# A change to a kernel

A Trainium2 kernel in raw Bass. Each change is traced through the code before it is run; then its result is given, and at the end why.

## The inputs

From the reference program:

~~~python
kernel_name = 'mk_vit_tower_d1_tok_img768_r4_e5d518'
~~~

The reference program's inputs, by name, type and shape:

~~~text
x: float32 [16, 2, 128, 128]
L0_tok_proj_w: float32 [192, 512]
L0_tok_proj_b: float32 [192]
L0_tok_pos_emb: float32 [1, 64, 192]
L0_attn_in_proj_w: float32 [768, 192]
L0_attn_conv_w: float32 [384, 1, 4]
L0_attn_conv_b: float32 [384]
L0_attn_x_proj_w: float32 [80, 384]
L0_attn_dt_proj_w: float32 [384, 48]
L0_attn_dt_proj_b: float32 [384]
L0_attn_A_log: float32 [384, 16]
L0_attn_D: float32 [384]
L0_attn_out_proj_w: float32 [192, 384]
L0_attn_alpha: float32 [384]
L0_attn_feature_gating: float32 [384]
L0_ffn_gate_w: float32 [8, 192]
L0_ffn_w1: float32 [8, 512, 192]
L0_ffn_w2: float32 [8, 192, 512]
L0_ffn_w3: float32 [8, 512, 192]
L0_ffn_ws1: float32 [512, 192]
L0_ffn_ws2: float32 [192, 512]
L0_ffn_ws3: float32 [512, 192]
~~~

## The kernel

This version passes the check below. Parts that the changes do not touch are left out, as marked.

~~~python
import numpy as np
import concourse.bass as bass
import concourse.mybir as mybir
from concourse.alu_op_type import AluOpType as ALU
from contextlib import ExitStack
F32 = mybir.dt.float32
F32R = mybir.dt.float32r
I32 = mybir.dt.int32
U32 = mybir.dt.uint32
ACT = mybir.ActivationFunctionType
AX = mybir.AxisListType
B, C_IN, IMG, PATCH = 16, 2, 128, 16
S = (IMG // PATCH) ** 2
D = 192
DA, DB = 128, D - 128
PD = C_IN * PATCH * PATCH
PK = PD // 128
T = B * S
TT = T // 128
G = 2
GT = T // G
GB = B // G
TPG = TT // G
I = 384
IC = I // 128
N = 16
# ... lines 27 to 29 left out
NB = N // NQ
PAIRS = TPG // 2
SLICES = NB * PAIRS
UNIT = 2 * NQ * 128
# ... lines 34 to 39 stand in the diff
HC = HID // 128
SLOT_TILES = (2 * T + E * 127) // 128
TILES = TT + SLOT_TILES
ROW = 2 * DA + 4
FIRST_EXPERT, WEIGHT, TOKEN = 2 * DA, 2 * DA + 1, 2 * DA + 3
# ... lines 45 to 47 left out
def program(nc, xT_d, projT_d, projb_d, pos_d, inT_d, par_d, xpT_d, dtT_d, outT_d, gateT_d, w13T_d, w2T_d, out_d):
    ctx = ExitStack()
    with ctx:
        def sb(name, shape, dt=F32):
            return ctx.enter_context(nc.sbuf_tensor(name, shape, dt))
        def sem(name):
            return ctx.enter_context(nc.semaphore(name))
        c_d = nc.dram_tensor("c_scratch", [G, NB, TPG, NQ, 128], F32).ap()
        rows_d = nc.dram_tensor("rows_scratch", [SLOT_TILES * 128, ROW], F32).ap()
        front_at = -(-nc.sbuf_base // 32) * 32
        sb("front_memory", [128, 3584])
        at = [front_at]
        def place(name, shape, dt=F32):
            size = -(-4 * int(np.prod(shape[1:])) // 32) * 32
            t = nc.alloc_sbuf_tensor_at(name, shape, dt, offset=at[0])
            at[0] += size
            return t
# ... lines 65 to 68 left out
        dtT = place("dtT", [R, I])
        posb = place("posb", [128, D])
# ... lines 71 to 77 stand in the diff
        sb("late_memory", [128, LATE])
        at[0] = late_at
        steps_and_inputs = place("dt_uT", [128, G, 2, IC, GT])
# ... lines 81 to 90 left out
        at[0] = late_at
        w13 = place("w13", [128, E + 1, 3, 2 * HID], F32R)
        assert at[0] == w13_end
        w13_raw = []
        for e in range(E + 1):
            at[0] = late_at + 4 * W13 * e + 4 * 2 * HID
# ... lines 97 to 103 stand in the diff
        te = place("te", [128, SLOT_TILES], I32)
        info = place("info", [128, SLOT_TILES, ROW - 2 * DA])
# ... lines 106 to 113 left out
        outT = sb("outT", [128, IC, D])
# ... lines 115 to 117 left out
        ones = sb("ones", [128, 128])
        before = sb("before", [128, 128])
        iota_i = sb("iota_i", [128, SLOT_TILES], I32)
# ... lines 121 to 126 stand in the diff
        mv = sb("mv", [128, TT, 2])
        veps = sb("veps", [128, TT])
        rstd = sb("rstd", [128, TT])
        xnT = sb("xnT", [128, 2, T])
# ... lines 131 to 138 stand in the diff
        ixf = place("ixf", [128, 2, TT])
        hot = place("hot", [128, 2, TT, E])
        mcum = place("mcum", [128, E, TT + 1])
# ... lines 142 to 153 left out
        sg = sb("sg", [128, G, IC, GT])
        msum = sb("msum", [128, E, TT + 1])
        same_expert = sb("same_expert", [128, E, TT + 1])
        token_i = sb("token_i", [128, TT + 1], I32)
        at[0] = sg_at
# ... lines 159 to 166 left out
        ps = ctx.enter_context(nc.psum_tensor("ps", [128, 8, 512], F32))
# ... lines 168 to 173 left out
        ld_w2s = sem("ld_w2s")
        raw_ld = [sem(f"raw_ld{v}") for v in range(2 * (E + 1))]
        high_ok = sem("high_ok")
        low_ok = sem("low_ok")
# ... lines 178 to 181 left out
        consts_ok = sem("consts_ok")
        patch_mm = sem("patch_mm")
        h0_ok = sem("h0_ok")
        aggr_ok = sem("aggr_ok")
        rstd_ok = sem("rstd_ok")
        xn_ok = sem("xn_ok")
        ends_ok = sem("ends_ok")
        xn_tr = sem("xn_tr")
        xnT_ok = sem("xnT_ok")
        in_mm = sem("in_mm")
        pads_ok = sem("pads_ok")
        hidden_ok = sem("hidden_ok")
# ... lines 194 to 217 left out
        dbu_mm = sem("dbu_mm")
        scan_ok = sem("scan_ok")
        cs_ok = sem("cs_ok")
        nsum_mm = sem("nsum_mm")
        yT_ok = sem("yT_ok")
        ysum_mm = sem("ysum_mm")
        y_ok = sem("y_ok")
        op_mm = sem("op_mm")
        h1_ok = sem("h1_ok")
        zero_ok = sem("zero_ok")
# ... lines 228 to 233 stand in the diff
        rank_mm = sem("rank_mm")
# ... lines 235 to 239 left out
        x_high_ok = sem("x_high_ok")
        x_low_ok = sem("x_low_ok")
        up_a = sem("up_a")
        up_c = sem("up_c")
        sa_ok = sem("sa_ok")
        hm_ok = sem("hm_ok")
# ... lines 246 to 252 left out
        token_ok = sem("token_ok")
# ... lines 254 to 261 stand in the diff
        def of_unit(n):
            return n // (IC * SLICES), n // SLICES % IC, n % SLICES
# ... lines 264 to 267 left out
        def yT(z):
# ... lines 269 to 317 stand in the diff
                    step(j * 2 + s, s % 2, False)
            for s in range(TILES - 2, TILES + 1):
                step(s, s % 2, True)
        @block.sync
        def _(sp):
            xT_v = xT_d.rearrange("(k p) t -> p k t", p=128)
            for t in range(TPG):
                sp.dma_start(xT[:, :, 128 * t:128 * (t + 1)], xT_v[:, :, 128 * t:128 * (t + 1)]).then_inc(ld_x[t], 16)
            sp.dma_start(xT[:, :, GT:T], xT_v[:, :, GT:T]).then_inc(ld_x[TPG], 16)
            def load_half(v):
                e, half = HALVES[v]
                if half == 0:
                    sp.dma_start(w13_raw[e][:, 0, :], w13T_d[e, 0:DA, :]).then_inc(raw_ld[v], 16)
                else:
                    for rows in (slice(0, DB), slice(DB, 128)):
                        sp.dma_start(w13_raw[e][rows, 1, :], w13T_d[e, DA:D, :]).then_inc(raw_ld[v], 16)
# ... lines 334 to 354 left out
            def load_w2(e):
                sp.dma_start(w2[:, e, :].rearrange("p (c d) -> p c d", c=HC),
                             w2T_d[e].rearrange("(c p) d -> p c d", p=128)).then_inc(ld_w2 if e else ld_w2s, 16)
            LAST = UNITS - SLICES
            sp.wait_ge(dbu_mm, IC * SLICES)
            sp.wait_ge(u_ok, G * IC)
            for v in range(IN_SCAN):
                load_half(v)
# ... lines 363 to 394 stand in the diff
            def store_shared(n):
                sp.wait_ge(ysb_ok, n + 1)
                sp.dma_start(sum_v[n], ysb[:, n % 2, :]).then_inc(y_st[n % 2], 16)
# ... lines 398 to 400 left out
            sp.wait_ge(scat_st, 16 * 2 * TT)
# ... lines 402 to 413 left out
            sp.wait_ge(sum_st, 16 * SLOT_TILES)
# ... lines 415 to 420 stand in the diff
            g, i, s = of_unit(n)
            pool.wait_ge(scan_ok, n + 1)
            if i == 0 and s % PAIRS == 0:
                pool.wait_ge(c_ld[s // PAIRS], 16 * (g + 1))
            pool.tensor_tensor(states[:, n % SLOTS, :], states[:, n % SLOTS, :], c_all[:, s, :],
                               ALU.mult).then_inc(cs_ok, 1)
        def inputs_of(eng, g, i):
            eng.wait_ge(dt_ok, IC * g + i + 1)
            end = dt[:, g, i, S - 1::S]
# ... lines 430 to 433 left out
        def _(pool):
            link = [0]
            def chain(ins):
                link[0] += 1
                ins.then_inc(pool_c, 1)
                pool.wait_ge(pool_c, link[0])
# ... lines 440 to 463 left out
            for n in range(UNITS):
# ... lines 465 to 467 left out
                if n in (36, 38):
                    pool.wait_ge(cs_ok, n + 1)
                    low_part(pool, (n - 36) // 2)
                    pool.wait_ge(low_ok, (n - 34) // 2)
# ... lines 472 to 484 stand in the diff
                    pool.indirect_dma_start(
                        out=rows_d, out_offset=bass.IndirectOffsetOnAxis(ap=pos_i[:, k, t:t + 1], axis=0),
                        in_=xn[:, t, :], in_offset=None).then_inc(scat_st, 16)
            def add_result(n, s, r):
                pool.tensor_copy(token_r[:, r:r + 1], token[:, n]).then_inc(token_ok, 1)
                pool.wait_ge(ysb_ok, s + 1)
                wait(pool, sum_st, s * 16 + 16 * -TT)
# ... lines 492 to 502 left out
                    add_result(bass.ds(j * 2 + n, 1), j * 2 + (n + TT), n % 2)
# ... lines 504 to 512 stand in the diff
        def _(act):
            link = [0]
            def chain(ins):
                link[0] += 1
                ins.then_inc(act_c, 1)
                act.wait_ge(act_c, link[0])
# ... lines 519 to 531 left out
            for z in range(0, SLOT_TILES, 4):
                end = min(z + 4, SLOT_TILES)
# ... lines 534 to 590 left out
            def y_transposed(z):
                act.wait_ge(nsum_mm, SLICES * (z + 1))
                if z >= 2:
                    act.wait_ge(ysum_mm, z - 1)
                act.activation(yT(z), summed_banks(z), ACT.Copy).then_inc(yT_ok, 1)
# ... lines 596 to 624 left out
            for k in range(4, G * IC * NB):
# ... lines 626 to 646 left out
                if k == 18:
                    act.wait_ge(dbu_mm, IC * SLICES)
                    for v in range(IN_SCAN):
                        high_part(act, v)
                if k == 18:
                    act.wait_ge(hidden_ok, 4 * IC)
                    act.activation(sg[:, 1, :, :], sg[:, 1, :, :], ACT.Silu).then_inc(hidden_ok, 1)
# ... lines 654 to 665 stand in the diff
                act.activation(xs_high[:, r, :, :], source, ACT.Copy).then_inc(x_high_ok, 1)
            def silu(s, r):
                act.wait_ge(up_a, s + 1)
                wait(act, hm_ok, s - 1)
                act.activation(sa[:, r, :], ps[:, r, :], ACT.Silu).then_inc(sa_ok, 1)
            def h_copy(s, r):
                act.wait_ge(hm_tr, s + 1)
# ... lines 673 to 688 stand in the diff
            link = [0]
            def chain(ins):
                link[0] += 1
                ins.then_inc(dve_c, 1)
                dve.wait_ge(dve_c, link[0])
# ... lines 694 to 696 left out
            def moments(g, added):
                tiles = range(TPG * g, TPG * (g + 1))
# ... lines 699 to 703 left out
            def summed_rows(g, add, added, last_norm=None):
                tiles = range(TPG * g, TPG * (g + 1))
                for t in tiles:
                    add(t)
                    if t > tiles[0]:
                        statistics(t - 1, added)
                    if last_norm and t == tiles[last_norm[1]]:
                        normed(last_norm[0])
                moments(g, added)
            def normed(n):
                dve.wait_ge(rstd_ok, n + 1)
                for t in range(TPG * (n % G), TPG * (n % G) + TPG):
                    dve.tensor_scalar(xn[:, t, 0:D], h0[:, t, :], mv[:, t, 0:1], rstd[:, t:t + 1],
                                      ALU.subtract, ALU.mult).then_inc(xn_ok, 1)
                if n >= G:
                    dve.wait_ge(xn_ok, TPG * (n + 1))
                    tiles = slice(TPG * (n % G), TPG * (n % G) + TPG)
                    dve.tensor_copy(xn[:, tiles, D:2 * DA], xn[:, tiles, DA:D]).then_inc(ends_ok, 1)
# ... lines 722 to 777 left out
            def scanned(n):
# ... lines 779 to 782 left out
                dve.tensor_tensor_scan(
                    states[:, n % SLOTS, :], decays[:, n // PAIRS % DBUF, n % PAIRS, :, :, :].rearrange("p q n s -> p (q n s)"),
                    unit_banks(n).rearrange("p b n -> p (b n)"), 0.0, ALU.mult, ALU.add).then_inc(scan_ok, 1)
            def gated_sum(z):
                g, i = z // IC, z % IC
                dve.wait_ge(ysum_mm, z + 1)
                dve.wait_ge(gate_ok, g + 1)
                dve.tensor_tensor(sg[:, g, i, :], ps[:, YBANK, :], sg[:, g, i, :], ALU.mult).then_inc(y_ok, 1)
# ... lines 791 to 796 stand in the diff
                if n in (2, 4):
# ... lines 798 to 800 left out
                if n == 8:
# ... lines 802 to 808 stand in the diff
                if n in (35, 37, 39):
# ... lines 810 to 838 stand in the diff
                    hot[:, :, :, :].rearrange("p k t e -> p (k t) e"),
                    iota[:, 0:E].unsqueeze(1).to_broadcast([128, 2 * TT, E]),
                    ixf[:, :, :].rearrange("p k t -> p (k t)").unsqueeze(2).to_broadcast([128, 2 * TT, E]),
                    ALU.is_equal))
                chain(dve.tensor_tensor(msum[:, :, 1:].rearrange("p e t -> p t e"), hot[:, 0, :, :], hot[:, 1, :, :],
                                        ALU.add))
                dve.tensor_tensor_scan(mcum[:, :, :].rearrange("p e t -> p (e t)"),
                                       same_expert[:, :, :].rearrange("p e t -> p (e t)"),
# ... lines 847 to 860 stand in the diff
                dve.tensor_copy(rank[:, :, :], ranks[:, :, 0:TT].rearrange("p e t -> p t e"))
                chain(dve.tensor_copy(cnt[:, :], ranks[:, :, TT]))
                gt_v = gt[:, :].rearrange("p (e k) -> p e k", k=TT)
                chain(dve.tensor_tensor(gt_v, cnt[:, :].unsqueeze(2).to_broadcast([128, E, TT]),
                                        steps[:, :].unsqueeze(1).to_broadcast([128, E, TT]), ALU.is_gt))
                chain(dve.tensor_reduce(ntile[:, :], gt_v, AX.X, ALU.add))
                chain(dve.tensor_tensor_scan(tend[:, :], ones[:, 0:E], ntile[:, :], 0.0, ALU.mult, ALU.add))
                chain(dve.tensor_tensor(base[:, :], tend[:, :], ntile[:, :], ALU.subtract))
            def slots():
                chain(dve.tensor_scalar(base[:, :], base[:, :], 128.0, None, ALU.mult))
                chain(dve.tensor_tensor(rank[:, :, :], rank[:, :, :],
                                        base[:, :].unsqueeze(1).to_broadcast([128, TT, E]), ALU.add))
                for k in range(2):
                    last = dve.tensor_tensor(hot[:, k, :, :], hot[:, k, :, :], rank[:, :, :], ALU.mult)
                chain(last)
                chain(dve.tensor_reduce(posf[:, :, :], hot[:, :, :, :], AX.X, ALU.add))
                dve.tensor_copy(pos_i[:, :, :], posf[:, :, :]).then_inc(pos_ok, 1)
            def tile_experts():
                chain(dve.tensor_tensor(tcmp[:, :, :], iota[:, :].unsqueeze(2).to_broadcast([128, SLOT_TILES, E]),
                                        tend[:, :].unsqueeze(1).to_broadcast([128, SLOT_TILES, E]), ALU.is_ge))
                chain(dve.tensor_reduce(tef[:, :], tcmp[:, :, :], AX.X, ALU.add))
                chain(dve.tensor_scalar(tef[:, :], tef[:, :], float(E - 1), None, ALU.min))
                dve.tensor_copy(te[:, :], tef[:, :]).then_inc(te_ok, 1)
            def slot_weights():
# ... lines 885 to 893 left out
                dve.tensor_tensor(weight[:, :], chosen[:, 0, :], chosen[:, 1, :], ALU.add).then_inc(slots_ok, 1)
                dve.wait_ge(slots_ok, 1)
                for r in range(2):
                    dve.wait_ge(y_st[r], 16 * TT // 2)
# ... lines 898 to 904 stand in the diff
                                  ALU.subtract).then_inc(x_low_ok, 1)
            def gated(s, r):
                dve.wait_ge(up_c, s + 1)
                dve.wait_ge(sa_ok, s + 1)
                dve.tensor_tensor(hm[:, r, :], ps[:, 2 + r, :], sa[:, r, :], ALU.mult).then_inc(hm_ok, 1)
            def result(s, r):
                dve.wait_ge(down_mm, s + 1)
                if isinstance(s, int) and s < TT:
                    wait(dve, y_st[r], 16 * (s // 2))
                    dve.tensor_tensor(ysb[:, r, :], ps[:, 6 + r, 0:D], h0[:, s, :], ALU.add).then_inc(ysb_ok, 1)
                    return
                if not isinstance(s, int) or s >= TT + 2:
                    dve.wait_ge(sum_st, s * 16 + -16 * (TT + 1))
                n = slice(s - TT, s - TT + 1) if isinstance(s, int) else bass.ds(s + -TT, 1)
# ... lines 919 to 931 stand in the diff
            def transposes(n):
                g = n % G
# ... lines 934 to 942 stand in the diff
                if n >= G:
                    pe.wait_ge(ends_ok, n - G + 1)
                for q in range(TPG):
                    last = pe.transpose(ps[0:end, banks[1], 128 * q:128 * (q + 1)], xn[:, TPG * g + q, DA:DA + end],
                                        ident[:, :])
                last.then_inc(xn_tr, 1)
# ... lines 949 to 978 left out
            def b_transposes(g):
                pe.wait_ge(ssm_ok, g + 1)
                rows = slice(ROW_B, ROW_B + N)
# ... lines 982 to 1048 left out
            def summed(n):
                z, s = n // SLICES, n % SLICES
                pe.wait_ge(cs_ok, n + 1)
                if s == 0:
                    if z >= 2:
                        pe.wait_ge(yT_ok, z - 1)
                    else:
                        pe.wait_ge(uT_ok, 1) if z == 0 else pe.wait_ge(hidden_ok, 2 * IC + 1)
                for q in range(2):
                    t = 2 * (s % PAIRS) + q
                    for c in range(NQ):
                        at_state = (q * NQ + c) * 128
                        last = pe.matmul(summed_banks(z)[:, 128 * t:128 * (t + 1)],
                                         states[:, n % SLOTS, at_state:at_state + 128], ident[:, :],
# ... lines 1063 to 1091 stand in the diff
                if n in (34, 36, 38, 40):
                    output((n - 34) // 2)
# ... lines 1094 to 1105 left out
                if n in (26, 28, 30):
                    if n == 26:
# ... lines 1108 to 1121 stand in the diff
            def x_transposes(s, r):
                if isinstance(s, int) and s < TT:
                    return
                pe.wait_ge(xs_ld[r], s * 8 + (16 - 8 * r - 8 * TT))
                pe.wait_ge(x_low_ok, s)
                pe.transpose(ps[:, 4, 0:128], xs[:, r, 0:DA], ident[:, :])
                pe.transpose(ps[:, 4, 128:256], xs[:, r, DA:], ident[:, :]).then_inc(xs_tr, 1)
            def expert(weights, s):
                if isinstance(s, int) and s < TT:
# ... lines 1131 to 1150 stand in the diff
                for c in range(HC):
                    last = pe.transpose(ps[:, 5, 128 * c:128 * (c + 1)], hm[:, r, 128 * c:128 * (c + 1)], ident[:, :])
                last.then_inc(hm_tr, 1)
# ... lines 1154 to 1161 stand in the diff
                for c in range(HC):
# ... lines 1163 to 1193 stand in the diff
           L0_attn_x_proj_w, L0_attn_dt_proj_w, L0_attn_dt_proj_b, L0_attn_A_log, L0_attn_D, L0_attn_out_proj_w,
# ... lines 1195 to 1229 left out
~~~

## The check

Each version is built for the chip and then run in the instruction-level simulator with its race detector on. The run must end, and the outputs must be finite and agree with the reference within bounds. A version can fail by a data race, a semaphore race, a deadlock, NaN or inf, wrong values, a read of memory that it has not written, or a refusal by the build. The simulator fills memory that was never written with NaN and refuses most reads of bytes that still belong to an earlier tile.

## Change 1, to the kernel above

~~~diff
--- before.py
+++ after.py
@@ -34,6 +34,7 @@
 UNITS = G * IC * SLICES
 ROW_B, ROW_C, XP = 64, 96, 112
 SLOTS, DBUF = 4, 3
+STAGED = 3
 POOL_SLICES = 5
 E = 8
 HID = 512
@@ -71,7 +72,9 @@
         projb = place("projb", [128, D])
         assert at[0] <= front_at + 4 * 3584
         at[0] = front_at
-        ends_high = place("ends_high", [128, 2, 2 * HID], F32R)
+        ends_high = place("ends_high", [128, STAGED, 2 * HID], F32R)
+        xs_high = place("xs_high", [128, 2, 2, 128], F32R)
+        assert at[0] <= front_at + 4 * 3584
         W13 = 3 * 2 * HID
         LATE = 37376
         late_at = -(-nc.sbuf_base // 32) * 32
@@ -97,7 +100,6 @@
             w13_raw.append(place(f"w13_raw{e}", [128, 2, 2 * HID]))
         w2 = place("w2", [128, E + 1, HC * D])
         xs = place("xs", [128, 2, 2 * DA])
-        xs_high = place("xs_high", [128, 2, 2, 128], F32R)
         xs_low = place("xs_low", [128, 2, 2, 128], F32R)
         ysb = place("ysb", [128, 2, D])
         tef = place("tef", [128, SLOT_TILES])
@@ -121,6 +123,7 @@
         iota = sb("iota", [128, SLOT_TILES])
         steps = sb("steps", [128, TT])
         neghalf = sb("neghalf", [128, TPG])
+        negmean = sb("negmean", [128, TPG])
         h0 = sb("h0", [128, TT, D])
         xn = sb("xn", [128, TT, ROW])
         stats = sb("stats", [128, TT, 6])
@@ -131,8 +134,8 @@
         ssm_at = -(-nc.sbuf_base // 32) * 32
         ssm = sb("ssm", [XP, G, GT])
         at[0] = ssm_at
-        lg = place("lg", [128, TT, E])
-        sc = place("sc", [128, TT, E])
+        lg = place("lg", [128, TT, E + 2])
+        sc = place("sc", [128, TT, E + 2])
         red = place("red", [128, 4, TT])
         m8 = place("m8", [128, TT, 8])
         ix = place("ix", [128, TT, 8], U32)
@@ -228,6 +231,8 @@
         zero_st = sem("zero_st")
         ids_ok = sem("ids_ok")
         lg_mm = sem("lg_mm")
+        lg_ok = sem("lg_ok")
+        top_ok = sem("top_ok")
         lmax_ok = sem("lmax_ok")
         lexp_ok = sem("lexp_ok")
         mcum_ok = sem("mcum_ok")
@@ -254,8 +259,10 @@
         add_start = sem("add_start")
         spare_st = sem("spare_st")
         sum_st = sem("sum_st")
+        def pair_bank(p):
+            return ps[:, 2 * p + 1, 0:2 * D].rearrange("p (q d) -> p q d", q=2)
         def with_output_bank(t):
-            return ps[:, YBANK if t > TPG and t % 2 else FBANK, 0:D]
+            return ps[:, FBANK, 0:D] if t < TPG else pair_bank((t - TPG) // 2)[:, t % 2, :]
         ORDER = [(0, 0), (0, 1), (0, 2), (1, 0), (1, 1), (1, 2), (0, 3), (0, 4), (0, 5), (1, 3), (1, 4), (1, 5)]
         PROJ_BANK = [4, 5, 6, 7, 4, 5, 5, 6, 7, 7, 7, 7]
         YBANK, FBANK = 6, 7
@@ -269,49 +276,53 @@
             return xnT[:, z % 2, GT * (z // IC):GT * (z // IC + 1)]
         rows_v = rows_d.rearrange("(s p) d -> s p d", p=128)
         sum_v = out_d.rearrange("(s p) d -> s p d", p=128)
-        HALVES = [(0, 0), (0, 1), (1, 0), (2, 0), (2, 1), (3, 0), (3, 1), (1, 1)] + [
-            (e, half) for e in range(4, E + 1) for half in range(2)]
-        IN_SCAN, BY_POOL = 2, 10
+        HALVES = [(0, 0), (0, 1), (8, 0), (1, 0), (2, 0), (2, 1), (3, 0), (3, 1), (4, 1), (1, 1), (4, 0), (5, 0),
+                  (5, 1), (6, 0), (6, 1), (7, 0), (7, 1), (8, 1)]
+        IN_SCAN, BY_POOL = 2, 5
         ENDS = [v for v in range(len(HALVES)) if HALVES[v][1]]
         def converted_at(s):
-            first = IN_SCAN + 2 * (s + 1)
-            return range(first, min(first + 2, len(HALVES))) if s >= -1 else range(0)
+            first = CONVERTED + 2 * (s - FIRST_STEP)
+            return range(first, min(first + 2, len(HALVES)))
         def low_at(s):
-            first = BY_POOL + 2 * (s - 3)
-            return range(first, min(first + 2, len(HALVES))) if s >= 3 else range(0)
+            first = BY_POOL + 1 + 2 * (s - FIRST_STEP)
+            return range(first, min(first + 2, len(HALVES)))
         def high_part(act, v):
             e, half = HALVES[v]
             act.wait_ge(raw_ld[v], 16 * (1 + half))
             if half == 0:
                 act.activation(w13[:, e, 0, :], w13_raw[e][:, 0, :], ACT.Copy).then_inc(high_ok, 1)
                 return
-            slot = ENDS.index(v) % 2
-            if ENDS.index(v) >= 2:
-                act.wait_ge(low_ok, ENDS[ENDS.index(v) - 2] + 1)
+            slot = ENDS.index(v) % STAGED
+            if ENDS.index(v) >= STAGED:
+                act.wait_ge(low_ok, ENDS[ENDS.index(v) - STAGED] + 1)
             act.activation(ends_high[DB:, slot, :], w13_raw[e][DB:, 1, :], ACT.Copy)
             act.activation(w13[0:DB, e, 2, :], w13_raw[e][0:DB, 1, :], ACT.Copy).then_inc(high_ok, 1)
         def low_part(eng, v):
             e, half = HALVES[v]
             eng.wait_ge(high_ok, v + 1)
             wait(eng, low_ok, v)
-            rows, high = (slice(DB, 128), ends_high[DB:, ENDS.index(v) % 2, :].bitcast(F32)) if half else (
+            rows, high = (slice(DB, 128), ends_high[DB:, ENDS.index(v) % STAGED, :].bitcast(F32)) if half else (
                 slice(0, 128), w13[:, e, 0, :].bitcast(F32))
             eng.tensor_tensor(w13[rows, e, 1 + half, :], w13_raw[e][rows, half, :], high,
                               ALU.subtract).then_inc(low_ok, 1)
         def wait(eng, signal, count):
             if not isinstance(count, int) or count > 0:
                 eng.wait_ge(signal, count)
+        def early_x(s):
+            if s < 2:
+                return ps[:, YBANK:FBANK + 1, 128 * s:128 * (s + 1)]
+            return xnT[:, :, 128 * s:128 * (s + 1)]
         block = ctx.enter_context(nc.Block())
+        FIRST_STEP, CONVERTED = 2, 10
         LOOP_START = TT + 5
         assert (TILES - 2 - LOOP_START) % 2 == 0
-        def stage_loop(eng, parts, between=None):
+        def stage_loop(eng, parts, between):
             def step(s, r, ends):
                 for lag, part in parts:
                     if not ends or 0 <= s + lag < TILES:
                         part(s + lag, (r + lag) % 2)
-            for s in range(-2, LOOP_START):
-                if between:
-                    between(s)
+            for s in range(FIRST_STEP, LOOP_START):
+                between(s)
                 step(s, s % 2, True)
             with eng.Fori(0, (TILES - 2 - LOOP_START) // 2) as j:
                 for s in range(LOOP_START, LOOP_START + 2):
@@ -363,32 +374,41 @@
             sp.wait_ge(ysum_mm, IC)
             for e in range(2):
                 load_w2(e)
+            sp.wait_ge(ysum_mm, IC + 1)
+            load_half(2)
             sp.wait_ge(decay_ok, G * IC * NB)
             sp.wait_ge(dbu_mm, LAST)
-            load_half(2)
+            load_half(3)
             sp.wait_ge(cs_ok, LAST + 1)
             load_w2(2)
-            for v in (3, 4):
-                sp.wait_ge(dbu_mm, LAST + v - 1)
+            for v in (4, 5):
+                sp.wait_ge(dbu_mm, LAST + v - 2)
                 load_half(v)
             sp.wait_ge(cs_ok, LAST + 3)
             load_w2(3)
             load_w2(4)
-            for v in (5, 6):
-                sp.wait_ge(dbu_mm, LAST + v)
+            sp.wait_ge(dbu_mm, LAST + 5)
+            load_half(6)
+            sp.wait_ge(dbu_mm, LAST + 6)
+            load_half(7)
+            sp.wait_ge(scan_ok, UNITS - 4)
+            load_half(8)
+            sp.wait_ge(dbu_mm, UNITS)
+            sp.wait_ge(scan_ok, UNITS - 2)
+            for v in range(9, 13):
                 load_half(v)
+            sp.wait_ge(scan_ok, UNITS)
+            load_half(13)
+            sp.wait_ge(nsum_mm, UNITS - 3)
+            load_half(14)
+            sp.wait_ge(nsum_mm, UNITS)
+            for v in (15, 16):
+                load_half(v)
+            sp.wait_ge(ysum_mm, G * IC)
+            load_half(17)
             sp.wait_ge(cs_ok, UNITS - 2)
             for e in range(5, E + 1):
                 load_w2(e)
-            sp.wait_ge(cs_ok, UNITS)
-            for v in range(7, 12):
-                load_half(v)
-            sp.wait_ge(nsum_mm, UNITS)
-            for v in range(12, 16):
-                load_half(v)
-            sp.wait_ge(ysum_mm, G * IC)
-            for v in range(16, len(HALVES)):
-                load_half(v)
             def load_rows(n, r):
                 wait(sp, xs_tr, n - 1)
                 sp.dma_start(xs[:, r, :], rows_v[n][:, 0:2 * DA]).then_inc(xs_ld[r], 16)
@@ -415,6 +435,8 @@
         def inverse_deviation(pool, chain, n):
             pool.wait_ge(aggr_ok, n + 1)
             sl = slice(TPG * (n % G), TPG * (n % G) + TPG)
+            if n == G:
+                pool.tensor_scalar(negmean[:, :], mv[:, sl, 0], -1.0, None, ALU.mult)
             chain(pool.tensor_scalar(veps[:, sl], mv[:, sl, 1], EPS, 1.0, ALU.add, ALU.mult))
             pool.tensor_tensor(rstd[:, sl], veps[:, sl], neghalf[:, :], ALU.pow).then_inc(rstd_ok, 1)
         def weighted(pool, n):
@@ -472,13 +494,10 @@
                 if n == 42:
                     inverse_deviation(pool, chain, G)
             pool.wait_ge(cs_ok, UNITS)
-            for v in range(IN_SCAN, IN_SCAN + 3):
-                low_part(pool, v)
-            pool.wait_ge(low_ok, IN_SCAN + 3)
-            inverse_deviation(pool, chain, G + 1)
-            for v in range(IN_SCAN + 3, BY_POOL):
+            for v in range(IN_SCAN, BY_POOL):
                 low_part(pool, v)
             pool.wait_ge(low_ok, BY_POOL)
+            inverse_deviation(pool, chain, G + 1)
             pool.wait_ge(pos_ok, 1)
             for t in range(TT):
                 for k in range(2):
@@ -504,9 +523,10 @@
         def transposed_to_sbuf(act, n):
             g = n % G
             act.wait_ge(xn_tr, n + 1)
-            banks, end = ((2, 3), DB) if n < G else ((FBANK, 4), 128)
+            banks, end = ((2, 3), DB) if n < G else ((4 if n > G else YBANK, FBANK), 128)
             act.activation(xnT[:, 0, g * GT:(g + 1) * GT], ps[:, banks[0], :], ACT.Copy).then_inc(xnT_ok, 1)
-            act.activation(xnT[0:end, 1, g * GT:(g + 1) * GT], ps[0:end, banks[1], :], ACT.Copy).then_inc(xnT_ok, 1)
+            if n <= G:
+                act.activation(xnT[0:end, 1, g * GT:(g + 1) * GT], ps[0:end, banks[1], :], ACT.Copy).then_inc(xnT_ok, 1)
             if n >= G:
                 act.wait_ge(xnT_ok, 2 * (n + 1))
         @block.scalar
@@ -654,12 +674,22 @@
                     gate_ends(1)
                 if k % NB == NB - 1 and k >= 2 * NB - 1:
                     y_transposed(k // NB - 1)
+            high_part(act, 2)
+            act.wait_ge(rstd_ok, G + 1)
+            for t in range(TPG):
+                last = act.activation(xn[:, t, 0:D], h0[:, t, :], ACT.Identity, bias=negmean[:, t:t + 1])
+            chain(last)
+            for t in range(TPG):
+                last = act.activation(xn[:, t, 0:D], xn[:, t, 0:D], ACT.Copy, scale=rstd[:, t:t + 1]).then_inc(xn_ok, 1)
+            act.wait_ge(xn_ok, TPG * (G + 1))
+            act.activation(xn[:, 0:TPG, D:2 * DA], xn[:, 0:TPG, DA:D], ACT.Copy).then_inc(ends_ok, 1)
+            for v in (3, 4):
+                high_part(act, v)
             transposed_to_sbuf(act, G)
-            act.wait_ge(cs_ok, UNITS - 1)
             def x_high(s, r):
                 wait(act, up_c, s - 1)
                 if isinstance(s, int) and s < TT:
-                    source = xnT[:, :, 128 * s:128 * (s + 1)]
+                    source = early_x(s)
                 else:
                     act.wait_ge(xs_tr, s + (1 - TT))
                     source = ps[:, 4, 0:256].rearrange("p (k n) -> p k n", k=2)
@@ -673,16 +703,29 @@
                 act.activation(hT[:, r, :, :], ps[:, 5, :].rearrange("p (c n) -> p c n", c=HC),
                                ACT.Copy).then_inc(hT_ok, 1)
             def between(s):
-                if s == 0:
-                    act.wait_ge(dbu_mm, UNITS)
-                    y_transposed(G * IC - 1)
-                if s == 1:
-                    transposed_to_sbuf(act, G + 1)
-                if s == 2:
-                    act.wait_ge(lmax_ok, 1)
-                    act.activation(sc[:, :, :], lg[:, :, :], ACT.Exp).then_inc(lexp_ok, 1)
                 for v in converted_at(s):
                     high_part(act, v)
+            x_high(0, 0)
+            x_high(1, 1)
+            act.preload_act_table_set("silu_and_others")
+            for v in (5, 6):
+                high_part(act, v)
+            act.wait_ge(dbu_mm, UNITS)
+            y_transposed(G * IC - 1)
+            high_part(act, 7)
+            silu(0, 0)
+            high_part(act, 8)
+            x_high(2, 0)
+            silu(1, 1)
+            high_part(act, 9)
+            h_copy(0, 0)
+            transposed_to_sbuf(act, G + 1)
+            x_high(3, 1)
+            act.preload_act_table_set("natural_log_exp_and_others")
+            act.wait_ge(lmax_ok, 1)
+            act.activation(sc[:, :, :], lg[:, :, :], ACT.Exp).then_inc(lexp_ok, 1)
+            silu(2, 0)
+            h_copy(1, 1)
             stage_loop(act, [(1, silu), (2, x_high), (0, h_copy)], between)
         @block.vector
         def _(dve):
@@ -791,6 +834,10 @@
             def with_output(t):
                 dve.wait_ge(op_mm, t + 1)
                 dve.tensor_tensor(h0[:, t, :], with_output_bank(t), h0[:, t, :], ALU.add).then_inc(h1_ok, 1)
+            def pair_with_output(p):
+                dve.wait_ge(op_mm, TPG + p + 1)
+                tiles = slice(TPG + 2 * p, TPG + 2 * p + 2)
+                dve.tensor_tensor(h0[:, tiles, :], pair_bank(p), h0[:, tiles, :], ALU.add).then_inc(h1_ok, 1)
             time_step(0, 0)
             for n in range(UNITS):
                 scanned(n)
@@ -802,7 +849,7 @@
                     b_columns(1)
                 if n in (16, 17, 18):
                     time_step(1, n - 16)
-                if n % SLICES == SLICES - 2 and n >= SLICES:
+                if n >= SLICES and n % SLICES == (SLICES // 2 if n > UNITS - SLICES else SLICES - 2):
                     gated_sum(n // SLICES - 1)
                 if n in (34, 36, 38, 40):
                     with_output((n - 34) // 2)
@@ -810,29 +857,35 @@
                     statistics((n - 35) // 2, h1_ok)
                 if n == 41:
                     moments(0, h1_ok)
-                if n == 45:
-                    normed(G)
-            def over_e(ap):
-                return ap.unsqueeze(2).to_broadcast([128, TT, E])
             def second_rows():
-                gated_sum(G * IC - 1)
-                summed_rows(1, with_output, h1_ok)
+                for p in range(2):
+                    pair_with_output(p)
+                for t in range(TPG, TT):
+                    dve.wait_ge(h1_ok, TPG + (t - TPG) // 2 + 1)
+                    last = dve.bn_stats(stats[:, t, :], h0[:, t, :])
+                chain(last)
+                for t in range(TPG, TT):
+                    last = dve.bn_aggr(mv[:, t, :], stats[:, t, :])
+                last.then_inc(aggr_ok, 1)
+            def read_logits(g):
+                dve.wait_ge(lg_mm, g + 1)
+                tiles = slice(TPG * g, TPG * (g + 1))
+                dve.tensor_copy(lg[:, tiles, 0:E], ps[:, 4, 0:TPG * E].rearrange("p (t e) -> p t e", t=TPG)
+                                ).then_inc(lg_ok, 1)
+            def largest(g):
+                dve.wait_ge(lg_ok, g + 1)
+                for t in range(TPG * g, TPG * (g + 1)):
+                    last = dve.max(m8[:, t, :], lg[:, t, 0:E])
+                last.then_inc(top_ok, 1)
+            def largest_at(g):
+                dve.wait_ge(top_ok, g + 1)
+                for t in range(TPG * g, TPG * (g + 1)):
+                    last = dve.max_index(ix[:, t, :], m8[:, t, :], lg[:, t, 0:E])
+                chain(last)
             def shifted_logits():
-                dve.wait_ge(lg_mm, G)
-                chain(dve.tensor_copy(lg[:, :, :], ps[:, 4, 0:TT * E].rearrange("p (t e) -> p t e", t=TT)))
-                chain(dve.tensor_reduce(red[:, 0, :], lg[:, :, :], AX.X, ALU.max))
-                dve.tensor_tensor(lg[:, :, :], lg[:, :, :], over_e(red[:, 0, :]), ALU.subtract).then_inc(lmax_ok, 1)
-            def top_two():
-                dve.wait_ge(lexp_ok, 1)
-                chain(dve.tensor_reduce(red[:, 1, :], sc[:, :, :], AX.X, ALU.add))
-                chain(dve.reciprocal(red[:, 1, :], red[:, 1, :]))
-                chain(dve.tensor_tensor(sc[:, :, :], sc[:, :, :], over_e(red[:, 1, :]), ALU.mult))
-                for t in range(TT):
-                    last = dve.max(m8[:, t, :], sc[:, t, :])
-                chain(last)
-                for t in range(TT):
-                    last = dve.max_index(ix[:, t, :], m8[:, t, :], sc[:, t, :])
-                chain(last)
+                chain(dve.tensor_copy(lg[:, :, E:E + 2], m8[:, :, 0:2]))
+                dve.tensor_tensor(lg[:, :, :], lg[:, :, :], m8[:, :, 0:1].to_broadcast([128, TT, E + 2]),
+                                  ALU.subtract).then_inc(lmax_ok, 1)
             def one_hots():
                 chain(dve.tensor_copy(ixf[:, :, :], ix[:, :, 0:2].rearrange("p t k -> p k t")))
                 chain(dve.tensor_tensor(
@@ -847,14 +900,18 @@
                                        msum[:, :, :].rearrange("p e t -> p (e t)"), 0.0,
                                        ALU.mult, ALU.add).then_inc(mcum_ok, 1)
             def token_weights():
-                chain(dve.tensor_tensor(red[:, 2, :], m8[:, :, 0], m8[:, :, 1], ALU.add))
+                dve.wait_ge(lexp_ok, 1)
+                chain(dve.tensor_reduce(red[:, 1, :], sc[:, :, 0:E], AX.X, ALU.add))
+                chain(dve.reciprocal(red[:, 1, :], red[:, 1, :]))
+                chain(dve.tensor_tensor(sc[:, :, E:E + 2], sc[:, :, E:E + 2],
+                                        red[:, 1, :].unsqueeze(2).to_broadcast([128, TT, 2]), ALU.mult))
+                chain(dve.tensor_tensor(red[:, 2, :], sc[:, :, E], sc[:, :, E + 1], ALU.add))
                 chain(dve.tensor_scalar(red[:, 2, :], red[:, 2, :], 1e-20, None, ALU.add))
                 chain(dve.reciprocal(red[:, 2, :], red[:, 2, :]))
                 dve.wait_ge(ids_ok, 1)
                 dve.tensor_copy(xn[:, :, FIRST_EXPERT], ixf[:, 0, :])
-                for k in range(2):
-                    last = dve.tensor_tensor(xn[:, :, WEIGHT + k], m8[:, :, k], red[:, 2, :], ALU.mult)
-                chain(last)
+                chain(dve.tensor_tensor(xn[:, :, WEIGHT:WEIGHT + 2], sc[:, :, E:E + 2],
+                                        red[:, 2, :].unsqueeze(2).to_broadcast([128, TT, 2]), ALU.mult))
             def tile_counts():
                 dve.wait_ge(rank_mm, 1)
                 ranks = ps[:, 4, 0:E * (TT + 1)].rearrange("p (e t) -> p e t", e=E)
@@ -898,7 +955,7 @@
             def x_low(s, r):
                 dve.wait_ge(x_high_ok, s + 1)
                 if isinstance(s, int) and s < TT:
-                    source = xnT[:, :, 128 * s:128 * (s + 1)]
+                    source = early_x(s)
                 else:
                     source = ps[:, 4, 0:256].rearrange("p (k n) -> p k n", k=2)
                 dve.tensor_tensor(xs_low[:, r, :, :], source, xs_high[:, r, :, :].bitcast(F32),
@@ -919,13 +976,40 @@
                 dve.tensor_tensor(ysb[:, r, :], ps[:, 6 + r, 0:D], weight[:, n].to_broadcast([128, D]),
                                   ALU.mult).then_inc(ysb_ok, 1)
             def between(s):
-                for stage in {0: (second_rows,), 2: (shifted_logits, top_two), 3: (one_hots, token_weights),
-                              4: (tile_counts, slots), 5: (tile_experts,), TT + 1: (slot_weights,)}.get(s, ()):
-                    stage()
-                if s == 1:
-                    normed(G + 1)
+                if s == FIRST_STEP + 1:
+                    tile_experts()
+                if s == TT + 1:
+                    slot_weights()
                 for v in low_at(s):
                     low_part(dve, v)
+            read_logits(0)
+            dve.wait_ge(cs_ok, UNITS - 1)
+            dve.wait_ge(x_high_ok, 2)
+            x_low(0, 0)
+            x_low(1, 1)
+            largest(0)
+            largest_at(0)
+            gated_sum(G * IC - 1)
+            second_rows()
+            gated(0, 0)
+            x_low(2, 0)
+            normed(G + 1)
+            dve.wait_ge(xn_tr, G + 2)
+            dve.tensor_copy(xnT[:, 1, GT:T], ps[:, FBANK, :]).then_inc(xnT_ok, 1)
+            gated(1, 1)
+            low_part(dve, BY_POOL)
+            read_logits(1)
+            largest(1)
+            dve.wait_ge(top_ok, G)
+            largest_at(1)
+            shifted_logits()
+            one_hots()
+            token_weights()
+            tile_counts()
+            slots()
+            x_low(3, 1)
+            result(0, 0)
+            gated(2, 0)
             stage_loop(dve, [(1, gated), (2, x_low), (-1, result)], between)
         @block.tensor
         def _(pe):
@@ -934,9 +1018,13 @@
                 if n < G:
                     banks, end = (2, 3), DB
                 else:
-                    banks, end = (FBANK, 4), 128
+                    banks, end = (4 if n > G else YBANK, FBANK), 128
                 if n == 1:
                     pe.wait_ge(xnT_ok, 2)
+                if n == G:
+                    pe.wait_ge(y_ok, G * IC - 1)
+                if n == G + 1:
+                    pe.wait_ge(lg_ok, 1)
                 for q in range(TPG):
                     pe.wait_ge(xn_ok, TPG * n + q + 1)
                     pe.transpose(ps[:, banks[0], 128 * q:128 * (q + 1)], xn[:, TPG * g + q, 0:DA], ident[:, :])
@@ -1063,29 +1151,41 @@
                                          start=(s == 0 and q == 0 and c == 0), stop=True, is_transpose=True,
                                          skip_group_check=True)
                 last.then_inc(nsum_mm, 1)
-            def skip_and_sum(z):
+            def skip(z):
                 g, i = z // IC, z % IC
                 if z:
                     pe.wait_ge(y_ok, z)
                 else:
                     pe.wait_ge(hidden_ok, 2 * IC + 2)
+                if z == G * IC - 1:
+                    pe.wait_ge(x_low_ok, 2)
                 pe.matmul(ps[:, YBANK, :], diagD[:, i, :], hid[g][:, i, :], start=True, stop=True)
+            def sum_after_skip(z):
                 pe.wait_ge(yT_ok, z + 1)
                 for q in range(TPG):
                     last = pe.matmul(ps[:, YBANK, 128 * q:128 * (q + 1)], yT(z)[:, 128 * q:128 * (q + 1)], ident[:, :],
                                      start=False, stop=True, is_transpose=True, skip_group_check=True)
                 last.then_inc(ysum_mm, 1)
             def output(t):
-                g, q = t // TPG, t % TPG
-                if q == 0:
-                    pe.wait_ge(y_ok, IC * (g + 1))
-                    pe.wait_ge(xnT_ok, 2 * (G + 1)) if g else pe.wait_ge(hidden_ok, 4 * IC)
-                if g == 0 and t or g and q >= 2:
-                    pe.wait_ge(h1_ok, t - g)
+                if t == 0:
+                    pe.wait_ge(y_ok, IC)
+                    pe.wait_ge(hidden_ok, 4 * IC)
+                else:
+                    pe.wait_ge(h1_ok, t)
                 for i in range(IC):
-                    last = pe.matmul(with_output_bank(t), sg[:, g, i, 128 * q:128 * (q + 1)], outT[:, i, :],
+                    last = pe.matmul(with_output_bank(t), sg[:, 0, i, 128 * t:128 * (t + 1)], outT[:, i, :],
                                      start=(i == 0), stop=(i == IC - 1))
                 last.then_inc(op_mm, 1)
+            def pair_output(p, chunks):
+                pe.wait_ge(y_ok, IC + chunks[-1] + 1)
+                pe.wait_ge(scan_ok, UNITS - 1 + p)
+                for q in range(2):
+                    t = 2 * p + q
+                    for i in chunks:
+                        last = pe.matmul(with_output_bank(TPG + t), sg[:, 1, i, 128 * t:128 * (t + 1)], outT[:, i, :],
+                                         start=(q == 0 and i == 0), stop=True, skip_group_check=True)
+                if chunks[-1] == IC - 1:
+                    last.then_inc(op_mm, 1)
             LAG = SLOTS - 1
             for n in range(UNITS):
                 inputs(n)
@@ -1108,14 +1208,12 @@
                         pe.wait_ge(uT_ok, IC * G)
                     project(3 * IC + (n - 26) // 2)
                 if n >= SLICES + LAG and n % SLICES == LAG + 1:
-                    skip_and_sum(n // SLICES - 1)
-            transposes(G)
-            for n in range(UNITS - LAG, UNITS - 1):
-                summed(n)
+                    skip(n // SLICES - 1)
+                    sum_after_skip(n // SLICES - 1)
             def logits(g):
-                pe.wait_ge(xnT_ok, 2 * (G + G))
+                pe.wait_ge(xnT_ok, 2 * (G + g + 1))
                 for t in range(TPG * g, TPG * (g + 1)):
-                    o = ps[:, 4, t * E:(t + 1) * E]
+                    o = ps[:, 4, (t - TPG * g) * E:(t - TPG * g + 1) * E]
                     pe.matmul(o, xnT[:, 0, 128 * t:128 * (t + 1)], gateTa[:, :], start=True, stop=False)
                     last = pe.matmul(o, xnT[0:DB, 1, 128 * t:128 * (t + 1)], gateTb[:, :], start=False, stop=True)
                 last.then_inc(lg_mm, 1)
@@ -1131,20 +1229,26 @@
                     return weights[:, 0]
                 n = slice(s - TT, s - TT + 1) if isinstance(s, int) else bass.ds(s + -TT, 1)
                 return weights[:, 1:E + 1][:, pe.value_load(te[0:1, n], min_val=0, max_val=E - 1)]
+            def up_half(s, r, we, c):
+                high, low = xs_high[:, r, :, :], xs_low[:, r, :, :]
+                o = ps[:, 2 * c + r, :]
+                wh, wl, ends = (we[:, k, c * HID:(c + 1) * HID] for k in range(3))
+                pe.matmul(o, high[:, 0, :], wh, start=True, stop=False)
+                pe.matmul(o, high[:, 0, :], wl, start=False, stop=False)
+                pe.matmul(o, low[:, 0, :], wh, start=False, stop=False)
+                pe.matmul(o, low[:, 0, :], wl, start=False, stop=False)
+                pe.matmul(o, high[:, 1, :], ends, start=False, stop=False)
+                return pe.matmul(o, low[:, 1, :], ends, start=False, stop=True)
+            def up_first(s, r, we):
+                pe.wait_ge(x_low_ok, s + 1)
+                wait(pe, hm_ok, s - 1)
+                up_half(s, r, we, 0).then_inc(up_a, 1)
+            def up_second(s, r, we):
+                up_half(s, r, we, 1).then_inc(up_c, 1)
             def up(s, r):
                 we = expert(w13, s)
-                pe.wait_ge(x_low_ok, s + 1)
-                wait(pe, hm_ok, s - 1)
-                high, low = xs_high[:, r, :, :], xs_low[:, r, :, :]
-                for c, done in ((0, up_a), (1, up_c)):
-                    o = ps[:, 2 * c + r, :]
-                    wh, wl, ends = (we[:, k, c * HID:(c + 1) * HID] for k in range(3))
-                    pe.matmul(o, high[:, 0, :], wh, start=True, stop=False)
-                    pe.matmul(o, high[:, 0, :], wl, start=False, stop=False)
-                    pe.matmul(o, low[:, 0, :], wh, start=False, stop=False)
-                    pe.matmul(o, low[:, 0, :], wl, start=False, stop=False)
-                    pe.matmul(o, high[:, 1, :], ends, start=False, stop=False)
-                    pe.matmul(o, low[:, 1, :], ends, start=False, stop=True).then_inc(done, 1)
+                up_first(s, r, we)
+                up_second(s, r, we)
             def h_transposes(s, r):
                 pe.wait_ge(hm_ok, s + 1)
                 wait(pe, hT_ok, s)
@@ -1154,8 +1258,6 @@
             def down(s, r):
                 we = expert(w2, s)
                 pe.wait_ge(hT_ok, s + 1)
-                if isinstance(s, int) and s == 0:
-                    pe.wait_ge(h1_ok, TT)
                 if isinstance(s, int) and s == 1:
                     pe.wait_ge(xnT_ok, 2 * (G + 2))
                 wait(pe, ysb_ok, s - 1)
@@ -1163,31 +1265,44 @@
                     last = pe.matmul(ps[:, 6 + r, 0:D], hT[:, r, c, :], we[:, c * D:(c + 1) * D],
                                      start=(c == 0), stop=(c == HC - 1))
                 last.then_inc(down_mm, 1)
+            def ranks():
+                pe.wait_ge(mcum_ok, 1)
+                pe.wait_ge(consts_ok, 3)
+                o = ps[:, 4, 0:E * (TT + 1)]
+                pe.matmul(o, ones[:, :], mcum[:, :, :].rearrange("p e t -> p (e t)"), start=True, stop=True)
+                pe.matmul(o.rearrange("p (e t) -> p e t", e=E)[:, :, 0:TT], before[:, :], msum[:, :, 1:],
+                          start=False, stop=True, skip_group_check=True).then_inc(rank_mm, 1)
             def between(s):
-                if s == -1:
-                    pe.wait_ge(ld_w2s, 16)
-                    pe.wait_ge(low_ok, 2)
-                if s == 0:
-                    summed(UNITS - 1)
-                    skip_and_sum(G * IC - 1)
-                    for t in range(TPG, TT):
-                        output(t)
-                if s == 1:
-                    transposes(G + 1)
-                if s == 2:
-                    logits(0)
-                    logits(1)
-                if s == 4:
-                    pe.wait_ge(mcum_ok, 1)
-                    pe.wait_ge(consts_ok, 3)
-                    o = ps[:, 4, 0:E * (TT + 1)]
-                    pe.matmul(o, ones[:, :], mcum[:, :, :].rearrange("p e t -> p (e t)"), start=True, stop=True)
-                    pe.matmul(o.rearrange("p (e t) -> p e t", e=E)[:, :, 0:TT], before[:, :], msum[:, :, 1:],
-                              start=False, stop=True, skip_group_check=True).then_inc(rank_mm, 1)
                 if s == TT - 1:
                     pe.wait_ge(te_ok, 1)
                     pe.wait_ge(ld_w2, 16 * E)
                     pe.wait_ge(low_ok, len(HALVES))
+            shared = w13[:, 0]
+            transposes(G)
+            summed(UNITS - 3)
+            logits(0)
+            pair_output(0, range(IC - 1))
+            summed(UNITS - 2)
+            pair_output(1, range(IC - 1))
+            skip(G * IC - 1)
+            summed(UNITS - 1)
+            sum_after_skip(G * IC - 1)
+            pe.wait_ge(ld_w2s, 16)
+            pe.wait_ge(low_ok, IN_SCAN)
+            up_first(0, 0, shared)
+            for p in range(2):
+                pair_output(p, range(IC - 1, IC))
+            up_second(0, 0, shared)
+            pe.wait_ge(h1_ok, TPG + 2)
+            up(1, 1)
+            h_transposes(0, 0)
+            transposes(G + 1)
+            down(0, 0)
+            logits(1)
+            up_first(2, 0, shared)
+            h_transposes(1, 1)
+            ranks()
+            up_second(2, 0, shared)
             stage_loop(pe, [(1, up), (2, x_transposes), (0, h_transposes), (-1, down)], between)
 _ARRAYS = ("xT", "projT", "projb", "pos", "inT", "params", "xpT", "dtT", "outT", "gateT", "w13T", "w2T")
 def kernel(x, L0_tok_proj_w, L0_tok_proj_b, L0_tok_pos_emb, L0_attn_in_proj_w, L0_attn_conv_w, L0_attn_conv_b,
~~~

### Trace

1. Hunks in order.
   - Constants: `STAGED = 3`.
   - Front memory: `ends_high` gains a slot, `xs_high` moves in, `xs_low` and what follows shift down.
   - New `negmean`; `lg`/`sc` widen to 10 columns; new `lg_ok`, `top_ok`.
   - `pair_bank` uses banks 1 and 3; `early_x` reads banks 6 and 7.
   - `HALVES` is reordered, with new waits for the SP loads.
   - Pool makes `negmean` and converts halves 2 to 4.
   - ACT normalises group 0 and runs a hand-written prologue.
   - DVE has paired output, top-two on logits, and its own prologue.
   - PE splits `skip`/`sum_after_skip`, adds `pair_output`, splits `up`, and has its own prologue. `stage_loop` starts at 2.

2. Sizes. TT=8 and TPG=4. The unit numbers imply UNITS=48, SLICES=8, NB=4, NQ=4. Front memory is 3\*1024\*4 + 512\*4 = 14336 bytes, exactly 4\*3584, so the assert holds. `lg` and `sc` grow by 32 floats in all. The lines ending the `ssm` overlay are left out, but its visible parts sum to 536 of 1024 floats.

3. Does `xs_low` now overlie data still in use? `w2` ends at float 34560 of the late area and `xs` at 35072, so `xs_low` is 35072..35584. The w2 load waits fit `c_all` ending at 37376, with slices 5 and 6 in that range. The placing line is left out. `dve.wait_ge(cs_ok, UNITS - 1)` precedes `x_low(0, 0)` and covers slices 0..6.

4. SP loads, 3072 floats per expert. Halves 3 to 7 keep the waits their (expert, half) had before.
   - Half 8, (4,1), at 14336..15360 waits scan 44.
   - Halves 9 to 12 wait dbu 48 and scan 46.
   - Half 13, at 19456, waits scan 48.
   - Half 14, at 20480, waits nsum 45.
   - Halves 15 and 16 wait nsum 48.

   These fit three 2048-float decay slots from 14336 (k=21 ends at scan 44, k=22 at 46, k=23 at 48) and states from 20480, slot 0 last used by unit 44. Half 2, (8,0), waits ysum 4. Its previous owner is on left-out lines, so no fault can be read there.

5. `HALVES` lists all 18 pairs once. ENDS is [1,5,7,8,9,12,14,16,17]. Half 8 waits low 2, 9 waits 6, 12 waits 8, 14 waits 9, 16 waits 10, 17 waits 13. Can half 9 block ACT for ever? Low 6 is DVE's `low_part(dve, BY_POOL)`, after `gated(1, 1)`. That needs `silu(1, 1)`, which ACT issues before `high_part(act, 9)`. DVE also waits `xn_tr` 4. PE reaches it after `h_transposes(0, 0)`, which needs only hm 1. Half 17 in ACT's `between(5)` needs low 13 in DVE's `between(5)`. DVE's step 4 needs silu(5) and x_high(6), both in ACT's step 4, and down(3), which needs h_copy(3). No cycle.

6. ACT normalisation. Does it read `negmean` unordered? Pool issues `negmean`, then the chained `veps`, then `rstd` with `rstd_ok`; ACT waits `rstd_ok` 3. The same partitions sit on the same Q7 core, which takes instruction N+1 after its share of N, and `chain` waits between. The two ACT passes over `xn` are split by `chain(last)`, the end copy by `xn_ok` 12. PE waits 9..12. DVE adds 13..16 only after `x_high_ok` 2, later than ACT's increments, so those waits cannot be met by the wrong engine. (h - mean)\*rstd is unchanged.

7. Banks 6 and 7. `transposes(G)` waits `y_ok` 5. That comes from `gated_sum(4)`, now at n=44, where PE's iteration 44 supplies ysum 5. PE needs yT 5 from ACT's k=23, which waits for earlier scans and for sums that PE makes before its iteration 44. ACT reads 6/7, DVE reads after `x_high_ok` 2, and PE's `skip(5)` waits `x_low_ok` 2. Bank 7 is next written by `transposes(G + 1)`, still later.

8. Bank 4. `y_transposed(4)` precedes ACT's `transposed_to_sbuf(G)`, on whose `xnT_ok` 6 `logits(0)` waits. `transposes(G + 1)` waits `lg_ok` 1. `logits(1)` waits `xnT_ok` 8, which needs both ACT's and DVE's increment, so no partial count passes. `ranks` waits `mcum_ok`, after `read_logits(1)`.

9. Pair banks. If units alternate over banks 0/1 and 2/3 (definition left out), scan 47 frees bank 1 and scan 48 frees bank 3. Does the second tile in a bank lose its group? Start is set only at q=0, i=0. The Trainium skill's PSUM page says that flag clears the bank's bits, and a later matmul without it overwrites clear elements and adds to set ones. So q=1, i=0 overwrites its own columns, and i=1, 2 add. No other start hits the bank before `op_mm` 5 and 6. `up(1, 1)` reuses banks 1 and 3 after `h1_ok` 6, which DVE reaches as 4+2.

10. Prologue on PE. `up_first(0)` takes bank 0 after `summed(47)`. `h_transposes(0)` takes bank 5 after yT 6. `down(0)` takes bank 6 after y 6. `down(1)` waits `xnT_ok` 8. `up_first(2)` waits hm 1, so silu(0) has read bank 0; `gated(0)` has read bank 2 before `up_second(2)`.

11. Buffer reuse. `x_high(2)` waits up_c 1 and `x_high(3)` up_c 2. DVE's `x_low` follows `x_high_ok`, so `xs_low` is free too. `gated(2)` overwrites `hm` slot 0: sa_ok 3 comes after ACT's `h_copy(0)`, which waited hm_tr 1.

12. Loop entry at s=2: PE up(3), h_transposes(2), down(1); ACT silu(3), x_high(4), h_copy(2); DVE gated(3), x_low(4), result(1). The prologue did exactly the earlier indices. DVE finishes halves 16, 17 at s=7, where PE waits low 18.

13. Routing. Maxima of logits give the same order as of softmax. `largest_at(1)` chains before the in-place subtraction. Columns 8 and 9 become exp(0) and exp(l2-l1), are divided by the sum, then renormalised; the result agrees. DVE waits lexp; ACT's Exp waits lmax only after `x_high(3, 1)`, which needs up_c 2, so both advance. The DVE `tile_counts` needs PE's `ranks`, which precedes `up_second(2)`, and `gated(2)` comes after it on DVE.

14. The diff adds two `preload_act_table_set` calls. The `natural_log_exp_and_others` set is named by the Trainium skill's ScalarE page; it does not say whether `silu_and_others` exists. No printed line makes it illegal.

15. Weighing: no fault was followed to an end. The riskiest new access is DVE's early write of `xs_low` over `c_all`, closed by `dve.wait_ge(cs_ok, UNITS - 1)`. Next come the early weight loads over scan buffers, closed by the scan and nsum waits under the inferred layout. The remaining doubt lies in left-out layout lines and the preload name. The forecast is a pass.

Verdict before the run: it passes the check (chance of passing: 77 in 100).

### Result

The version passed the check. It also gave the right result on a Trainium2 chip.

## Why change 1 passed

A near version failed with a data race:

~~~text
PsumBankConflict: PSUM bank conflict (core 0): DVE READ(ps) and the earlier Activation READ(ps) both use PSUM bank 6, partitions 0-31, and nothing orders them: the earlier instruction is Activation instruction #281 and engine DVE is only synchronized with Activation instructions through #280.
Prior Instruction I-957 : ACT Activation out=[dt.float32r@xs_high_57_set+256:[[512, 128], [1, 256]]] in=[dt.float32@ps_set+3200:[[4096, 128], [512, 2], [1, 128]], 0, 1, 0] func=ActivationFunctionType.Copy  update:S[x_high_ok]++1
[cut]
~~~

From that version to this one:

~~~diff
--- before.py
+++ after.py
@@ -985,4 +985,5 @@
             read_logits(0)
             dve.wait_ge(cs_ok, UNITS - 1)
+            dve.wait_ge(x_high_ok, 2)
             x_low(0, 0)
             x_low(1, 1)
@@ -1183,5 +1184,5 @@
                     for i in chunks:
                         last = pe.matmul(with_output_bank(TPG + t), sg[:, 1, i, 128 * t:128 * (t + 1)], outT[:, i, :],
-                                         start=(i == 0), stop=True, skip_group_check=True)
+                                         start=(q == 0 and i == 0), stop=True, skip_group_check=True)
                 if chunks[-1] == IC - 1:
                     last.then_inc(op_mm, 1)
~~~

The tightest place is the early use of banks 6 and 7. `x_high(0, 0)` and `x_high(1, 1)` on ACT and `x_low(0, 0)` and `x_low(1, 1)` on DVE all read both banks through `early_x`. `x_low(0, 0)` itself waits only `x_high_ok` 1, which leaves ACT's second read open. The near version raced there: its message gives ACT's input as `ps_set+3200`, which is 6\*512+128, the `s = 1` read of bank 6. DVE was synchronised only through #280, and #281 is that read. Here `dve.wait_ge(x_high_ok, 2)` orders both ACT reads before either DVE read.

The rule comes from the message and from the Trainium skill's PSUM page: two engines on one bank and quadrant collide even when both only read.

The other differing line is `start=(q == 0 and i == 0)`. With `start=(i == 0)`, the q=1 start clears the bank's bits after q=0 has summed i=0 and 1, so q=0's later i=2 matmul would overwrite that sum. That follows from the PSUM page's rule on `first_mm`; the near run stopped at the race, so this effect is not run.

The trace in hindsight. The forecast was right. Step 7 decided it: "DVE reads after `x_high_ok` 2" is the order the near version lacked, though the step does not say that two reads collide. Step 9 closes the start flag correctly. Step 15 ranks the `xs_low` write over `c_all` as riskiest; the near run failed at bank 6 instead, with the `cs_ok` wait present in both versions. Steps 3, 4 and 9 rest on inferred layout or bank alternation, and step 14 left the name `silu_and_others` open. The pass shows that the build accepts the preload and that the checker finds no race in those overlays; the chip run gave the right result.

To carry over. when a change makes ScalarE and VectorE both read one PSUM bank, check that every read by one engine is ordered against every read by the other, including a neighbouring slice's; and when two accumulations open at once share a bank and quadrant, check that only the first matmul there carries the start flag.
